# Startup load order and queue placement, plus instruction order inside the attention pipeline step on the tensor and vector engines

A Trainium2 kernel in raw Bass, reviewed for correctness before it was run.

## The reference

~~~python
import numpy as np
import jax
import jax.numpy as jnp
def _softmax(x, axis=-1):
    return jax.nn.softmax(x, axis=axis)
def _gelu(x):
    return jax.nn.gelu(x, approximate=True)
def _silu(x):
    return jax.nn.silu(x)
def _sigmoid(x):
    return jax.nn.sigmoid(x)
def _layernorm(x, axis=-1, eps=1e-05):
    m = jnp.mean(x, axis=axis, keepdims=True)
    v = jnp.var(x, axis=axis, keepdims=True)
    return (x - m) / jnp.sqrt(v + eps)
def _scatter_add(tgt, idx, src, axis=0):
    return tgt.at[idx].add(src)
def _segment_sum(src, seg, n):
    return jax.ops.segment_sum(src, seg, n)
kernel_name = 'mk_seq_postln_d1_jaxref_r8_cfa84f'
def setup_inputs(seed: int=0):
    np.random.seed(seed)
    _w = jnp.asarray
    def _L0_attn_setup():
        import jax, jax.numpy as jnp
        import numpy as np
        D_MODEL = 128
        NUM_HEADS = 16
        HEAD_DIM = D_MODEL // NUM_HEADS
        THETA = 10000.0
        B, T = (4, 256)
        def _cos_sin(seq_len, head_dim, theta):
            freqs = 1.0 / theta ** (jnp.arange(0, head_dim, 2, dtype=jnp.float32) / head_dim)
            t = jnp.arange(seq_len, dtype=jnp.float32)
            angles = jnp.outer(t, freqs)
            return jnp.concatenate([jnp.cos(angles), jnp.sin(angles)], axis=-1)
        def _apply_rope(x, cos_sin):
            x1 = x[..., 0::2]
            x2 = x[..., 1::2]
            half = x.shape[-1] // 2
            cos = cos_sin[:, :half]
            sin = cos_sin[:, half:]
            out = jnp.stack([x1 * cos - x2 * sin, x1 * sin + x2 * cos], axis=-1)
            return out.reshape(x.shape)
        key = jax.random.key(seed)
        k1, k2, k3 = jax.random.split(key, 3)
        x = jax.random.normal(k1, (B, T, D_MODEL), dtype=jnp.float32)
        W_qkv = jax.random.normal(k2, (3 * D_MODEL, D_MODEL), dtype=jnp.float32) * D_MODEL ** (-0.5)
        W_out = jax.random.normal(k3, (D_MODEL, D_MODEL), dtype=jnp.float32) * D_MODEL ** (-0.5)
        return {'x': x, 'W_qkv': W_qkv, 'W_out': W_out}
    _L0_attn_in = _L0_attn_setup()
    def _L0_ffn_setup():
        import jax, jax.numpy as jnp
        import numpy as np
        DIM = 128
        def _reference_tuple_inner(x, W_r, W_k, W_v, mu_r, mu_k):
            B, T, C = x.shape
            x_prev = jnp.concatenate([jnp.zeros((B, 1, C), x.dtype), x[:, :-1, :]], axis=1)
            xr = mu_r * x + (1.0 - mu_r) * x_prev
            xk = mu_k * x + (1.0 - mu_k) * x_prev
            r = jax.nn.sigmoid(jnp.einsum('btc,dc->btd', xr, W_r))
            k = jnp.einsum('btc,dc->btd', xk, W_k)
            k_act = jnp.square(jax.nn.relu(k))
            out = r * jnp.einsum('btc,dc->btd', k_act, W_v)
            new_state = x[:, -1, :]
            return (out, new_state)
        key = jax.random.key(seed)
        ks = jax.random.split(key, 6)
        B, T, C = (8, 256, DIM)
        x = jax.random.normal(ks[0], (B, T, C), dtype=jnp.float32)
        s = 1.0 / np.sqrt(C)
        W_r = jax.random.uniform(ks[1], (C, C), jnp.float32, -s, s)
        W_k = jax.random.uniform(ks[2], (C, C), jnp.float32, -s, s)
        W_v = jax.random.uniform(ks[3], (C, C), jnp.float32, -s, s)
        mu_r = jax.random.uniform(ks[4], (C,), jnp.float32)
        mu_k = jax.random.uniform(ks[5], (C,), jnp.float32)
        return {'x': x, 'W_r': W_r, 'W_k': W_k, 'W_v': W_v, 'mu_r': mu_r, 'mu_k': mu_k}
    _L0_ffn_in = _L0_ffn_setup()
    _d = {'L0_attn_x': _L0_attn_in['x'], 'L0_attn_W_qkv': _L0_attn_in['W_qkv'], 'L0_attn_W_out': _L0_attn_in['W_out'], 'L0_ffn_W_r': _L0_ffn_in['W_r'], 'L0_ffn_W_k': _L0_ffn_in['W_k'], 'L0_ffn_W_v': _L0_ffn_in['W_v'], 'L0_ffn_mu_r': _L0_ffn_in['mu_r'], 'L0_ffn_mu_k': _L0_ffn_in['mu_k']}
    _x0 = _d['L0_attn_x']
    _d['L0_attn_x'] = jax.random.normal(jax.random.fold_in(jax.random.key(seed), 1), (8, 512, 128), dtype=_x0.dtype)
    del _x0
    return _d
def reference(L0_attn_x, L0_attn_W_qkv, L0_attn_W_out, L0_ffn_W_r, L0_ffn_W_k, L0_ffn_W_v, L0_ffn_mu_r, L0_ffn_mu_k):
    def _L0_attn_ref(x, W_qkv, W_out):
        import jax, jax.numpy as jnp
        import numpy as np
        D_MODEL = 128
        NUM_HEADS = 16
        HEAD_DIM = D_MODEL // NUM_HEADS
        THETA = 10000.0
        B, T = (4, 256)
        def _cos_sin(seq_len, head_dim, theta):
            freqs = 1.0 / theta ** (jnp.arange(0, head_dim, 2, dtype=jnp.float32) / head_dim)
            t = jnp.arange(seq_len, dtype=jnp.float32)
            angles = jnp.outer(t, freqs)
            return jnp.concatenate([jnp.cos(angles), jnp.sin(angles)], axis=-1)
        def _apply_rope(x, cos_sin):
            x1 = x[..., 0::2]
            x2 = x[..., 1::2]
            half = x.shape[-1] // 2
            cos = cos_sin[:, :half]
            sin = cos_sin[:, half:]
            out = jnp.stack([x1 * cos - x2 * sin, x1 * sin + x2 * cos], axis=-1)
            return out.reshape(x.shape)
        Bsz, Tlen, _ = x.shape
        qkv = jnp.einsum('bti,oi->bto', x, W_qkv)
        qkv = qkv.reshape(Bsz, Tlen, 3 * NUM_HEADS, HEAD_DIM).transpose(0, 2, 1, 3)
        q, k, v = jnp.split(qkv, 3, axis=1)
        cos_sin = _cos_sin(Tlen, HEAD_DIM, THETA)
        q = _apply_rope(q, cos_sin)
        k = _apply_rope(k, cos_sin)
        scores = jnp.einsum('bhqd,bhkd->bhqk', q, k) / np.sqrt(HEAD_DIM).astype(np.float32)
        causal = jnp.tril(jnp.ones((Tlen, Tlen), dtype=bool))
        scores = jnp.where(causal[None, None], scores, -jnp.inf)
        attn = jax.nn.softmax(scores, axis=-1)
        o = jnp.einsum('bhqk,bhkd->bhqd', attn, v)
        o = o.transpose(0, 2, 1, 3).reshape(Bsz, Tlen, D_MODEL)
        return jnp.einsum('bti,oi->bto', o, W_out)
    def _L0_ffn_ref(x, W_r, W_k, W_v, mu_r, mu_k):
        import jax, jax.numpy as jnp
        import numpy as np
        DIM = 128
        def _reference_tuple_inner(x, W_r, W_k, W_v, mu_r, mu_k):
            B, T, C = x.shape
            x_prev = jnp.concatenate([jnp.zeros((B, 1, C), x.dtype), x[:, :-1, :]], axis=1)
            xr = mu_r * x + (1.0 - mu_r) * x_prev
            xk = mu_k * x + (1.0 - mu_k) * x_prev
            r = jax.nn.sigmoid(jnp.einsum('btc,dc->btd', xr, W_r))
            k = jnp.einsum('btc,dc->btd', xk, W_k)
            k_act = jnp.square(jax.nn.relu(k))
            out = r * jnp.einsum('btc,dc->btd', k_act, W_v)
            new_state = x[:, -1, :]
            return (out, new_state)
        return _reference_tuple_inner(x, W_r, W_k, W_v, mu_r, mu_k)[0]
    x = L0_attn_x
    x = _layernorm(x + _L0_attn_ref(x, L0_attn_W_qkv, L0_attn_W_out), axis=-1)
    x = _layernorm(x + _L0_ffn_ref(x, L0_ffn_W_r, L0_ffn_W_k, L0_ffn_W_v, L0_ffn_mu_r, L0_ffn_mu_k), axis=-1)
    return x
_drawn_inputs = setup_inputs
def setup_inputs(seed=0):
    import zlib
    import numpy as np
    out = dict(_drawn_inputs(seed))
    spreads = {}
    factors = {'L0_ffn_W_r': 3.17, 'L0_ffn_mu_r': 6.286}
    for name, (base, spread) in spreads.items():
        noise = np.random.default_rng([zlib.crc32(name.encode()), seed]).standard_normal(out[name].shape)
        drawn = base * np.exp(spread * noise) if base else spread * noise
        out[name] = jnp.asarray(drawn.astype(out[name].dtype))
    for name, factor in factors.items():
        out[name] = (out[name] * factor).astype(out[name].dtype)
    return out
~~~

## The kernel before

This version passed the check below.

Parts that the change does not touch are left out, as marked.

~~~python
import concourse.bass as bass
from concourse import mybir
from contextlib import ExitStack
B, T, D = 8, 512, 128
H, HD = 16, 8
G = 4
NG = H // G
NB = T // 128
NN = B * NG
PARTS = 3
KR = PARTS * PARTS * HD
KM = KR + PARTS
VW = 32
EPS = 1e-5
NEG = -3.0e38
SCALE = float(HD) ** -0.5
TWO_ONES = 1.0019378662109375
def attention_block(nc, x, x_t, w_q, w_k, w_v, w_out, w_ffn, mu_r, mu_k, rope_cos, rope_sin, eye,
                    q_parts, k_parts, out):
    f32 = mybir.dt.float32
    bf16 = mybir.dt.bfloat16
    ALU = mybir.AluOpType
    ACT = mybir.ActivationFunctionType
    AX = mybir.AxisListType
    out_rows = out.rearrange("(n b) (i p) d -> n p (b i) d", b=2, p=128)
    ctx = ExitStack()
    with ctx:
        def sb(name, shape, dt=f32):
            return ctx.enter_context(nc.sbuf_tensor(name, shape, dt))
        def sem(name):
            return ctx.enter_context(nc.semaphore(name))
        ident = sb("ident", [128, 128])
        ident_b = sb("ident_b", [128, 128], bf16)
        cos = sb("cos", [128, T])
        sin = sb("sin", [128, T])
        wq_t = sb("wq_t", [128, 2, 128])
        wk_t = sb("wk_t", [128, 2, 128])
        wv_t = sb("wv_t", [128, 128])
# ... lines 39 to 42 left out
        z_all = sb("z_all", [128, B * NB, 128])
        v_all = sb("v_all", [128, B * NB, 128])
        stats = sb("stats", [128, B * NB, 6])
        mean = sb("mean", [128, B * NB])
        rstd = sb("rstd", [128, B * NB])
        half = sb("half", [128, B * NB])
        var = sb("var", [128, B * NB])
        std = sb("std", [128, B * NB])
        shift = sb("shift", [128, B * NB])
        xt = sb("xt", [128, 2, T])
        rot_a = sb("rot_a", [128, 2, T])
        rot_b = sb("rot_b", [128, 2, T])
        rot = sb("rot", [128, 2, 2, T])
        rest = sb("rest", [128, 2, T])
        split = sb("split", [128, 2, 2, PARTS, T], bf16)
        qa = sb("qa", [KM, NG, G * T], bf16)
        ka = sb("ka", [KM, NG, G * T], bf16)
        vs = sb("vs", [128, NG, NB, G, VW])
        probs = sb("probs", [128, 2, 10, 512])
        diag = sb("diag", [128, 2, 2 * G, 128])
        nbefore = sb("nbefore", [128, G, NB - 1])
        nmax = sb("nmax", [128, 2, G * NB])
        nmax_rest = sb("nmax_rest", [128, G * NB])
        nsplit = sb("nsplit", [128, 2, 128], bf16)
        nmax_t = sb("nmax_t", [PARTS * G * NB, 2, 128], bf16)
        o_raw = sb("o_raw", [128, T])
        den_inv = sb("den_inv", [128, NB, G])
        o_tok = sb("o_tok", [128, NB, H, HD])
        o_t = sb("o_t", [128, T])
        x1 = sb("x1", [128, 2, NB, 128])
        x1_t = sb("x1_t", [128, 2, T + 1])
        scaled = sb("scaled", [128, 2, T])
        mixed = sb("mixed", [128, 2, 2, T])
        k_relu = sb("k_relu", [128, 2, T])
        k_sq = sb("k_sq", [128, 2, T])
        gate = sb("gate", [128, 2, T])
        gated = o_t
        bank = [ctx.enter_context(nc.psum_tensor(f"bank{i}", [128, 512], f32)) for i in range(2)]
        wide = [ctx.enter_context(nc.psum_tensor(f"wide{i}", [128, 1024], f32)) for i in range(2)]
        ps_o = ctx.enter_context(nc.psum_tensor("ps_o", [128, 512], f32))
        ps_m = ctx.enter_context(nc.psum_tensor("ps_m", [128, 512], f32))
        ps_qk = [wide[0][:, 0:512], wide[0][:, 512:1024], wide[1][:, 0:512], wide[1][:, 512:1024]]
        ps_v = [ps_o, ps_m]
        ps_x1t, ps_fv = bank, [ps_o, ps_m]
        ps_k, ps_r = [wide[s][:, 0:512] for s in range(2)], [wide[s][:, 512:1024] for s in range(2)]
        S = {n: sem(n) for n in (
            "weights_in late_weights_in consts_in rope_in z_in mu_in fills ka_ones ident_cast mu_ready "
            "q_mul qs_mul k_mul ks_mul q_ps qs_ps k_ps ks_ps v_ps v_ready "
            "diag_ps diag_copied diag_masked diag_reduced p1_ready p1_reduced nmax_ready ns_chain ns_ready mt_ps mt_ready "
            "p2_ready exp_done v_slot mask_done av_done o_ready ot_raw_ps den_ready o_normed "
            "otok_ps ot_ready y_ps z_ready z_stats "
            "norm_chain var_ready std_ready x1_ready x1_kept x1_ps x1t_ready scaled "
            "mix_r mix_k fk_ps r_ps relu_done sq_done gate_ready fv_ps gated_done z2_ready "
            "z2_stats shift_ready out_ready out_ready_act out_scaled out_ready_pool stored").split()}
        xt_ld = [sem(f"xt_ld{s}") for s in range(2)]
        rot_done = [sem(f"rot_done_{u}") for u in "qk"]
        hi_done = [sem(f"hi_done_{u}") for u in "qk"]
        rest_done = [sem(f"rest_done_{u}") for u in "qk"]
        mid_done = [sem(f"mid_done_{u}") for u in "qk"]
        lo_done = [sem(f"lo_done_{u}") for u in "qk"]
        parked = [[sem(f"parked_{u}{s}") for s in range(2)] for u in "qk"]
        qk_ld = [sem(f"qk_ld{c}") for c in range(NG)]
        max_ld = [sem(f"max_ld{c}") for c in range(NG)]
        block = ctx.enter_context(nc.Block())
        mul_of = [S["q_mul"], S["qs_mul"], S["k_mul"], S["ks_mul"]]
        ps_of = [S["q_ps"], S["qs_ps"], S["k_ps"], S["ks_ps"]]
        def turns(eng, turn, lead):
            first = 1 if lead < 3 else 0
            last = (B - lead) // 2 if lead >= 3 else B // 2 - 1
            for m in range(-lead, 2 * first):
                turn(m, m // 2, m % 2)
            with eng.Fori(first, last) as i:
                for s in range(2):
                    turn(2 * i + s, i, s)
            for m in range(2 * last, B):
                turn(m, m // 2, m % 2)
        def batch(m, i, s, lead):
            n = m + lead
            if isinstance(n, int) and not 0 <= n < B:
                return None
            return n, i + (s + lead) // 2, (s + lead) % 2
        def after(eng, semaphore, value):
            if not (isinstance(value, int) and value <= 0):
                eng.wait_ge(semaphore, value)
        def groups(eng, step):
            for b in (-1, 0):
                for c in range(NG):
                    step(b, c)
            with eng.Fori(1, B - 1) as b:
                for c in range(NG):
                    step(b, c)
            for c in range(NG):
                step(B - 1, c)
        def ahead(b, c, lead):
            bb, cc = b + (c + lead) // NG, (c + lead) % NG
            n = NG * bb + cc
            if isinstance(n, int) and not 0 <= n < NN:
                return None
            return n, bb, cc
        PARK = (32, 16)
        LOAD = 16 * 2 * PARTS
        BEFORE = [(2, 0, 4, 2), (3, 0, 2, 1), (3, 2, 2, 1), (1, 0, 4, 4)]
        @block.sync
        def _(sp):
            sp.dma_start(wq_t[:, :, :], w_q).then_inc(S["weights_in"], 16)
            sp.dma_start(xt[:, 0, :], x_t[:, 0:T]).then_inc(xt_ld[0], 16)
            sp.dma_start(wk_t[:, :, :], w_k).then_inc(S["weights_in"], 16)
            sp.dma_start(wv_t[:, :], w_v).then_inc(S["weights_in"], 16)
            sp.dma_start(cos[:, :], rope_cos).then_inc(S["rope_in"], 16)
            sp.dma_start(sin[:, :], rope_sin).then_inc(S["rope_in"], 16)
            sp.dma_start(xt[:, 1, :], x_t[:, T:2 * T]).then_inc(xt_ld[1], 16)
            sp.dma_start(ident[:, :], eye).then_inc(S["consts_in"], 16)
            sp.dma_start(wo_t[:, :], w_out).then_inc(S["late_weights_in"], 16)
            sp.dma_start(ffn_t[:, :, :], w_ffn).then_inc(S["late_weights_in"], 16)
            sp.dma_start(mu[:, 0:1], mu_r.rearrange("(p a) -> p a", a=1)).then_inc(S["mu_in"], 16)
            sp.dma_start(mu[:, 1:2], mu_k.rearrange("(p a) -> p a", a=1)).then_inc(S["mu_in"], 16)
            sp.dma_start(z_all[:, :, :], x.rearrange("b (i p) d -> p (b i) d", p=128)).then_inc(S["z_in"], 16)
            def load(n, bb, cc):
                def rows(parts, lo):
                    return parts[bb, lo:lo + PARTS, 32 * cc:32 * cc + 32].rearrange("a (d g) t -> a d (g t)", g=G)
                for r in range(PARTS):
                    sp.dma_start(ka[24 * r:24 * r + 24, cc, :], rows(k_parts, 0)).then_inc(qk_ld[cc], 16)
                    sp.dma_start(qa[24 * r:24 * r + 24, cc, :], rows(q_parts, r)).then_inc(qk_ld[cc], 16)
            def park(m, i, s):
                done, far = batch(m, i, s, 0), batch(m, i, s, 2)
                if done and far:
                    n, ii, ss = far
                    sp.wait_ge(S["v_ps"], n - 1)
                    sp.dma_start(xt[:, ss, :], x_t[:, bass.ds(n * T, T)]).then_inc(xt_ld[ss], 16)
                if isinstance(m, int) and m >= B - 2:
                    if m == B - 2:
                        sp.wait_ge(S["ka_ones"], 1)
                        for u in range(2):
                            sp.wait_ge(parked[u][0], PARK[u])
                    for cc in range(2):
                        load(2 * (m - B + 2) + cc, 0, 2 * (m - B + 2) + cc)
                if done:
                    n, ii, ss = done
                    sp.wait_ge(lo_done[0], n + 1)
                    sp.dma_start(q_parts[n, 0:PARTS].rearrange("a p t -> p a t"),
                                 split[:, 0, ss]).then_inc(parked[0][ss], 16)
                    sp.dma_start(q_parts[n, PARTS:].rearrange("a p t -> p a t"),
                                 split[:, 0, ss, 0:PARTS - 1]).then_inc(parked[0][ss], 16)
                    sp.wait_ge(lo_done[1], n + 1)
                    sp.dma_start(k_parts[n].rearrange("a p t -> p a t"), split[:, 1, ss]).then_inc(parked[1][ss], 16)
            turns(sp, park, 1)
            def feed(b, c):
                g = ahead(b, c, 4)
                if g and not (isinstance(b, int) and b < 0):
                    if isinstance(b, int) and g[0] == NG:
                        for u in range(2):
                            for s in range(2):
                                sp.wait_ge(parked[u][s], PARK[u] * (B // 2))
                    sp.wait_ge(S["p2_ready"], 10 * (g[0] - 3))
                    load(*g)
            groups(sp, feed)
            with sp.Fori(0, B // 2) as i:
                sp.wait_ge(S["out_ready"], i + 1)
                sp.wait_ge(S["out_ready_act"], i + 1)
                sp.wait_ge(S["out_ready_pool"], i + 1)
                sp.dma_start(out_rows[i], z_all[:, bass.ds(2 * i * NB, 2 * NB), :]).then_inc(S["stored"], 16)
            sp.wait_ge(S["stored"], 16 * (B // 2))
        @block.tensor
        def _(pe):
            pe.wait_ge(S["weights_in"], 16 * 3)
            def project(m, i, s):
                new = batch(m, i, s, 1)
                if not new:
                    return
                n, ii, ss = new
                pe.wait_ge(xt_ld[ss], 16 * (ii + 1))
                for a, w in enumerate((wq_t[:, 0, :], wq_t[:, 1, :], wk_t[:, 0, :], wk_t[:, 1, :])):
                    after(pe, mul_of[a], n)
                    pe.matmul(ps_qk[a], w, xt[:, ss, :], start=True, stop=True).then_inc(ps_of[a], 1)
                after(pe, S["v_ready"], n - 1)
                for j in range(NB):
                    mm = pe.matmul(ps_v[ss][:, 128 * j:128 * j + 128], xt[:, ss, 128 * j:128 * j + 128],
                                   wv_t[:, :], start=True, stop=True)
                mm.then_inc(S["v_ps"], 1)
            turns(pe, project, 1)
            for m in mul_of:
                pe.wait_ge(m, B)
            pe.wait_ge(S["v_ready"], B)
            pe.wait_ge(S["ident_cast"], 1)
            pe.wait_ge(S["late_weights_in"], 32)
            def diagonal_tile(g, t):
                n, bb, cc = g
                if t == 0:
                    after(pe, S["p1_reduced"], 4 * n)
                else:
                    pe.wait_ge(S["diag_copied"], 2 * n + 1)
                for i in range(2):
                    for h in range(G):
                        tok = T * h + 128 * (2 * t + i)
                        mm = pe.matmul(wide[1][:, 512 * i + 128 * h:512 * i + 128 * h + 128],
                                       qa[0:KR, cc, tok:tok + 128], ka[0:KR, cc, tok:tok + 128], start=True, stop=True)
                mm.then_inc(S["diag_ps"], 1)
            def before_tile(g, t):
                n, bb, cc = g
                if t == 0:
                    pe.wait_ge(qk_ld[cc], LOAD * (bb + 1))
                    after(pe, S["p1_reduced"], 4 * n - 1)
                elif t == 3:
                    pe.wait_ge(S["diag_copied"], 2 * n + 2)
                else:
                    pe.wait_ge(S["p1_reduced"], 4 * n + t)
                i, g0, heads, per = BEFORE[t]
                keys = 128 * i
                for h in range(heads):
                    at = 512 * (h // per) + keys * (h % per)
                    tok = T * (g0 + h)
                    mm = pe.matmul(wide[t // 3][:, at:at + keys], qa[0:KR, cc, tok + keys:tok + keys + 128],
                                   ka[0:KR, cc, tok:tok + keys], start=True, stop=True)
                mm.then_inc(S["p1_ready"], 1)
            def p2_tile(g, t):
                n, bb, cc = g
                if t == 0:
                    pe.wait_ge(max_ld[cc], 16 * (bb + 1))
                if not (isinstance(n, int) and n == 0 and t < 2):
                    pe.wait_ge(S["exp_done"], 10 * n + t - 1)
                def block_of(h, j, at):
# ... lines 264 to 305 left out
            def step(b, c):
# ... lines 307 to 312 left out
                        diagonal_tile(new, t)
                def p2(t):
                    if scored:
                        p2_tile(scored, t)
                def pv(j):
                    if mult:
                        av(mult, j)
                def max_part():
                    if maxed:
                        if post:
                            after(pe, S["o_normed"], post[0])
                            if c == 0:
                                after(pe, S["z_ready"], post[1])
                        max_transpose(maxed)
                def post_part():
                    if post:
                        if maxed:
                            pe.wait_ge(S["mt_ready"], maxed[0] + 1)
                        else:
                            pe.wait_ge(S["o_normed"], post[0])
                        o_transposes(post)
                def batch_transposes():
                    pe.wait_ge(S["o_normed"], post[0] + 1)
                    for j in range(NB):
                        mm = pe.transpose(ps_m[:, 128 * j:128 * j + 128],
                                          o_tok[:, j].rearrange("p h d -> p (h d)"), ident[:, :])
                    mm.then_inc(S["otok_ps"], 1)
                def batch_projection():
                    pe.wait_ge(S["ot_ready"], post[1] + 1)
                    for j in range(NB):
                        mm = pe.matmul(ps_m[:, 128 * j:128 * j + 128], o_t[:, 128 * j:128 * j + 128],
                                       wo_t[:, :], start=True, stop=True)
                    mm.then_inc(S["y_ps"], 1)
                whole = post and c == NG - 1
                p2(0)
                p1(0)
                p2(1)
                diagonal(0)
                pv(0)
                p2(2)
                p2(3)
                p1(1)
                pv(1)
                max_part()
                p2(4)
                diagonal(1)
                p2(5)
                p1(2)
                pv(3)
                post_part()
                p2(6)
                p2(7)
                p1(3)
                if whole:
                    batch_transposes()
                p2(8)
                pv(2)
                p2(9)
                if whole:
                    batch_projection()
            groups(pe, step)
            pe.wait_ge(S["exp_done"], 10 * NN)
            def channel_mix(m, i, s):
                new, mid, old = (batch(m, i, s, k) for k in (2, 1, 0))
                if isinstance(m, int) and m == -1:
                    pe.wait_ge(S["z_ready"], B)
                if mid:
                    n, _, ss = mid
                    pe.wait_ge(S["mix_k"], n + 1)
                    after(pe, S["relu_done"], n - 1)
                    pe.matmul(ps_k[ss], ffn_t[:, 1, :], mixed[:, ss, 1, :], start=True, stop=True).then_inc(S["fk_ps"], 1)
                if new:
                    n, _, ss = new
                    pe.wait_ge(S["x1_ready"], n + 1)
                    after(pe, S["x1t_ready"], n - 1)
                    for j in range(NB):
                        mm = pe.transpose(ps_x1t[ss][:, 128 * j:128 * j + 128], x1[:, ss, j, :], ident[:, :])
                    mm.then_inc(S["x1_ps"], 1)
                if old:
                    n, _, ss = old
                    pe.wait_ge(S["sq_done"], n + 1)
                    after(pe, S["gated_done"], n - 1)
                    for j in range(NB):
                        mm = pe.matmul(ps_fv[ss][:, 128 * j:128 * j + 128], k_sq[:, ss, 128 * j:128 * j + 128],
                                       ffn_t[:, 2, :], start=True, stop=True)
                    mm.then_inc(S["fv_ps"], 1)
                if mid:
                    n, _, ss = mid
                    pe.wait_ge(S["mix_r"], n + 1)
                    after(pe, S["gate_ready"], n - 1)
                    for j in range(NB):
                        mm = pe.matmul(ps_r[ss][:, 128 * j:128 * j + 128], mixed[:, ss, 0, 128 * j:128 * j + 128],
                                       ffn_t[:, 0, :], start=True, stop=True)
                    mm.then_inc(S["r_ps"], 1)
            turns(pe, channel_mix, 2)
        @block.scalar
        def _(act):
            def copy(dst, src):
                return act.activation(dst, src, ACT.Copy)
            def root(k, lo, hi):
                act.wait_ge(S["var_ready"], k)
                act.activation(std[:, lo * NB:hi * NB], var[:, lo * NB:hi * NB], ACT.Sqrt).then_inc(S["std_ready"], 1)
            def split_parts(m, i, s):
                n, ii, ss = batch(m, i, s, 0)
                def first(u):
                    act.wait_ge(rot_done[u], n + 1)
                    after(act, parked[u][ss], PARK[u] * ii)
                    copy(split[:, u, ss, 0], rot[:, ss, u, :]).then_inc(hi_done[u], 1)
                def second(u):
                    act.wait_ge(rest_done[u], n + 1)
                    copy(split[:, u, ss, 1], rest[:, u, :]).then_inc(mid_done[u], 1)
                first(0)
                second(0)
                first(1)
                act.wait_ge(S["v_ps"], n + 1)
                copy(v_all[:, bass.ds(n * NB, NB), :].rearrange("p i d -> p (i d)"), ps_v[ss][:, :]).then_inc(S["v_ready"], 1)
                second(1)
            turns(act, split_parts, 0)
            def step(b, c):
                new, maxed, scored, mult, post = (ahead(b, c, k) for k in (4, 3, 2, 1, 0))
                def exps(t0, t1):
                    if not scored:
                        return
                    n, bb, cc = scored
                    for t in range(t0, t1):
                        if t == 0 and not (isinstance(n, int) and n < 2):
                            act.wait_ge(S["av_done"], n - 1)
                        act.wait_ge(S["p2_ready"], 10 * n + t + 1)
                        act.activation(probs[:, cc % 2, t, :], bank[t % 2][:, :], ACT.Exp,
                                       scale=SCALE).then_inc(S["exp_done"], 1)
                if isinstance(b, int) and b == B - 1 and c == 2:
                    root(1, 0, B - 1)
                def diagonal_out(h):
                    if new:
                        n = new[0]
                        act.wait_ge(S["diag_ps"], 2 * n + h + 1)
                        after(act, S["diag_reduced"], 2 * n + h - 1)
                        copy(diag[:, h].rearrange("p x k -> p (x k)"), wide[1][:, :]).then_inc(S["diag_copied"], 1)
                exps(0, 2)
                diagonal_out(0)
                exps(2, 5)
                diagonal_out(1)
                exps(5, 6)
                if maxed:
# ... lines 457 to 460 left out
                exps(6, 8)
                if post and c == NG - 1:
                    act.wait_ge(S["otok_ps"], post[1] + 1)
                    act.wait_ge(S["y_ps"], post[1])
# ... lines 465 to 471 left out
            groups(act, step)
            act.wait_ge(S["mu_in"], 32)
            def mix(m, i, s):
                new, mid = (batch(m, i, s, k) for k in (2, 1))
                if isinstance(m, int) and m == -1:
                    root(2, B - 1, B)
                if mid:
# ... lines 479 to 513 left out
        def _(dve):
            dve.memset(vs[:, :, :, :, :], 1.0).then_inc(S["fills"], 1)
            dve.memset(x1_t[:, :, 0:1], 0.0).then_inc(S["fills"], 1)
            dve.memset(nsplit[:, :, :], 0.0).then_inc(S["fills"], 1)
            dve.wait_ge(S["rope_in"], 32)
            def rotate(m, i, s):
                new, old = batch(m, i, s, 1), batch(m, i, s, 0)
                for u in range(2):
# ... lines 522 to 526 left out
                    if new:
                        n = new[0]
                        for a in (2 * u, 2 * u + 1):
                            dve.wait_ge(ps_of[a], n + 1)
                            after(dve, rot_done[u], n)
                            dst, table = ((rot_a, cos), (rot_b, sin))[a % 2]
                            dve.tensor_tensor(dst[:, u, :], ps_qk[a], table[:, :], ALU.mult).then_inc(mul_of[a], 1)
            turns(dve, rotate, 1)
            dve.wait_ge(S["consts_in"], 16)
            dve.tensor_copy(ident_b[:, :], ident[:, :]).then_inc(S["ident_cast"], 1)
            dve.wait_ge(S["mu_in"], 32)
            dve.tensor_scalar(mu_rest[:, :], mu[:, :], -1.0, 1.0, ALU.mult, ALU.add).then_inc(S["mu_ready"], 1)
            def step(b, c):
                new, maxed, post = (ahead(b, c, k) for k in (4, 3, 0))
                def statistics(bb):
                    dve.wait_ge(S["z_ready"], bb + 1)
                    for j in range(NB):
                        dve.bn_stats(stats[:, bass.ds(bb * NB + j, 1), :].rearrange("p a k -> p (a k)"),
                                     z_all[:, bass.ds(bb * NB + j, 1), :].rearrange("p a d -> p (a d)")).then_inc(S["z_stats"], 1)
                def reduce(t):
                    n, bb, cc = new
                    if t == 0:
                        after(dve, S["nmax_ready"], n)
                    dve.wait_ge(S["p1_ready"], 4 * n + t + 1)
                    i, g0, heads, per = BEFORE[t]
                    keys = 128 * i
                    src = wide[t // 3][:, :].rearrange("p (k n) -> p k n", n=512)[:, :, 0:keys]
                    if per > 1:
                        src = wide[t // 3][:, 0:keys * heads].rearrange("p (h m) -> p h m", m=keys)
                    dve.tensor_reduce(nbefore[:, g0:g0 + heads, i - 1], src, AX.X, ALU.max,
                                      negate=True).then_inc(S["p1_reduced"], 1)
                def reduce_diagonal(h):
                    n, bb, cc = new
                    if h == 0 and not (isinstance(n, int) and n < 2):
                        dve.wait_ge(S["ns_ready"], n - 1)
                    dve.wait_ge(S["diag_masked"], 2 * n + h + 1)
                    dst = nmax[:, cc % 2, :].rearrange("p (g i) -> p i g", i=NB)[:, 2 * h:2 * h + 2, :]
                    dve.tensor_reduce(dst, diag[:, h].rearrange("p (i g) k -> p i g k", i=2), AX.X, ALU.max,
                                      negate=True).then_inc(S["diag_reduced"], 1)
                def combine():
                    n, bb, cc = new
                    dve.wait_ge(S["p1_reduced"], 4 * n + 4)
                    dve.wait_ge(S["diag_reduced"], 2 * n + 2)
                    both = nmax[:, cc % 2, :].rearrange("p (g i) -> p g i", i=NB)[:, :, 1:]
                    dve.tensor_tensor(both, both, nbefore[:, :, :], ALU.min).then_inc(S["nmax_ready"], 1)
                if new:
                    reduce(0)
                    reduce(1)
                if maxed:
                    n, bb, cc = maxed
                    dve.wait_ge(S["mt_ps"], n + 1)
                    if not (isinstance(n, int) and n < 2):
                        b2, c2 = bb + (cc - 2) // NG, (cc - 2) % NG
                        dve.wait_ge(max_ld[c2], 16 * (b2 + 1))
                    dve.tensor_copy(nmax_t[:, cc % 2, :], ps_m[0:PARTS * G * NB, 0:64].bitcast(bf16)).then_inc(S["mt_ready"], 1)
                if c == 0 and not (isinstance(b, int) and b < 1):
                    statistics(b - 1)
                if new:
                    reduce_diagonal(0)
                    reduce(2)
                if post:
                    n, bb, cc = post
                    o = ps_m[:, :].rearrange("p (j g w) -> p j g w", j=NB, g=G)
                    dve.wait_ge(S["ot_raw_ps"], n + 1)
                    dve.wait_ge(S["o_normed"], n)
                    dve.wait_ge(S["otok_ps"], bb)
                    dve.reciprocal(den_inv[:, :, :], o[:, :, :, HD]).then_inc(S["den_ready"], 1)
                    dve.wait_ge(S["den_ready"], n + 1)
                    dve.tensor_tensor(o_tok[:, :, G * cc:G * cc + G, :], o[:, :, :, 0:HD],
                                      den_inv[:, :, :].unsqueeze(3).to_broadcast((128, NB, G, HD)), ALU.mult).then_inc(S["o_normed"], 1)
                if new:
                    reduce(3)
                    reduce_diagonal(1)
                    combine()
                if isinstance(b, int) and b == B - 1:
                    if c == 1:
                        dve.wait_ge(S["z_stats"], (B - 1) * NB)
                        variances(0, B - 1)
                    if c == 2:
                        inverse_roots(1, 0, B - 1)
                    if c == 3:
                        mix(-3, -2, 1)
                if post and c == NG - 1:
                    bb = post[1]
                    if isinstance(bb, int) and bb == 0 or not isinstance(bb, int):
                        dve.wait_ge(S["z_in"], 16)
                    dve.wait_ge(S["y_ps"], bb + 1)
                    z = z_all[:, bass.ds(bb * NB, NB), :]
                    dve.tensor_tensor(z, ps_m[:, :].rearrange("p (i d) -> p i d", i=NB), z, ALU.add).then_inc(S["z_ready"], 1)
                    if isinstance(bb, int) and bb == B - 1:
                        statistics(bb)
            chain = [0]
            def link(ins):
                chain[0] += 1
                ins.then_inc(S["norm_chain"], 1)
                dve.wait_ge(S["norm_chain"], chain[0])
            def variances(lo, hi):
                at = slice(lo * NB, hi * NB)
                m_even, q_even, m_odd, q_odd = (stats[:, at, a] for a in (1, 2, 4, 5))
                h, v = half[:, at], var[:, at]
                link(dve.tensor_tensor(h, m_even, m_odd, ALU.subtract))
                link(dve.tensor_scalar(h, h, 0.5, None, ALU.mult))
                link(dve.tensor_tensor(mean[:, at], h, m_odd, ALU.add))
# ... lines 630 to 644 left out
            def mix(m, i, s):
                new, mid, old, summed = (batch(m, i, s, k) for k in (3, 2, 1, 0))
                def mixed_input(a, name, nth):
# ... lines 648 to 650 left out
                    dve.scalar_tensor_tensor(out=mixed[:, ss, a, :], in0=x1_t[:, ss, 0:T],
                                             scalar=mu_rest[:, a:a + 1], in1=scaled[:, a, :],
                                             op0=ALU.mult, op1=ALU.add).then_inc(S[name], 1)
                if isinstance(m, int) and m == -2:
                    dve.wait_ge(S["z_stats"], B * NB)
                    variances(B - 1, B)
                if isinstance(m, int) and m == -1:
                    inverse_roots(2, B - 1, B)
                if isinstance(m, int) and m == B - 2:
                    dve.wait_ge(S["z2_stats"], (B - 2) * NB)
                    variances(0, B - 2)
# ... lines 662 to 684 left out
            groups(dve, step)
            dve.wait_ge(S["mu_ready"], 1)
            def mix_rest(m, i, s):
                if not (isinstance(m, int) and m == -3):
                    mix(m, i, s)
            turns(dve, mix_rest, 3)
# ... lines 691 to 704 left out
        def _(pool):
            def wait(semaphore, value):
                pool.wait_ge(semaphore, value)
                pool.nop(nofuse=True)
            pool.memset(ka[64:KM, :, :].bitcast(f32), TWO_ONES).then_inc(S["ka_ones"], 1)
            pool.wait_ge(S["ka_ones"], 1)
            def rotate(m, i, s):
                new, old = batch(m, i, s, 1), batch(m, i, s, 0)
# ... lines 713 to 724 left out
            pool.wait_ge(S["v_ready"], B)
            pool.wait_ge(S["fills"], 3)
            def step(b, c):
                new, maxed, scored = (ahead(b, c, k) for k in (4, 3, 2))
                if new:
                    n, bb, cc = new
                    if not (isinstance(n, int) and n < 4):
                        wait(S["av_done"], n - 3)
                    src = v_all[:, bass.ds(bb * NB, NB), 32 * cc:32 * cc + 32].rearrange("p j (g d) -> p j g d", g=G)
                    pool.tensor_copy(vs[:, cc, :, :, 0:HD], src).then_inc(S["v_slot"], 1)
                if maxed:
                    n, bb, cc = maxed
                    nm, rest_, parts = nmax[:, cc % 2, :], nmax_rest[:, :], nsplit[:, cc % 2, :]
                    wait(S["nmax_ready"], n + 1)
                    if not (isinstance(n, int) and n < 2):
                        wait(S["mt_ps"], n - 1)
                    pool.tensor_copy(parts[:, 0:16], nm).then_inc(S["ns_chain"], 1)
# ... lines 742 to 798 left out
def shape_constants():
# ... lines 800 to 802 left out
    d_of_row = np.arange(128) // G % HD
    cos = np.cos(angles).T[d_of_row // 2]
    sin = np.sin(angles).T[d_of_row // 2] * np.where(d_of_row % 2, 1.0, -1.0)[:, None]
    eye = np.eye(128)
    return {n: np.ascontiguousarray(a, dtype=np.float32)
            for n, a in (("rope_cos", cos), ("rope_sin", sin), ("eye", eye))}
def kernel(L0_attn_x, L0_attn_W_qkv, L0_attn_W_out, L0_ffn_W_r, L0_ffn_W_k, L0_ffn_W_v, L0_ffn_mu_r, L0_ffn_mu_k):
    import numpy as _np
# ... lines 811 to 819 left out
    given = [("x", L0_attn_x), ("x_t", _np.asarray(L0_attn_x).reshape(B * T, D).T),
             ("w_q", wq[rows].transpose(2, 0, 1)), ("w_k", wk[rows].transpose(2, 0, 1)), ("w_v", wv.T),
             ("w_out", _np.asarray(L0_attn_W_out).T),
             ("w_ffn", _np.stack([_np.asarray(L0_ffn_W_r).T, _np.asarray(L0_ffn_W_k).T,
                                  _np.asarray(L0_ffn_W_v).T], axis=1)),
             ("mu_r", L0_ffn_mu_r), ("mu_k", L0_ffn_mu_k)]
    for name, a in given + list(shape_constants().items()):
        a = _np.ascontiguousarray(a)
        arrays[f"in_{name}"] = a
        args.append(nc.dram_tensor(f"in_{name}", a.shape, _mybir.dt.from_np(a.dtype), kind="ExternalInput").ap())
    for name, parts in (("q_parts", 2 * PARTS - 1), ("k_parts", PARTS)):
        args.append(nc.dram_tensor(name, (B, parts, 128, T), _mybir.dt.bfloat16, kind="Internal").ap())
    args.append(nc.dram_tensor("out_0", (B, T, D), _mybir.dt.float32, kind="ExternalOutput").ap())
# ... lines 833 to 836 left out
~~~

## The change

The change shortens the start of the kernel and smooths the steady state. The query weights get their own semaphore, so the first two projections can start before the key and value weights land. The rotary tables are issued from the scalar engine's queue so that they no longer sit between the early loads on the sync queue. Within a pipeline step, the small value product `pv(3)` moves ahead of the score tiles `p2(5)` and `p1(2)` on the tensor engine, and the layer-norm statistics of the finished batch move ahead of the vector engine's wait for the transposed maxima.

~~~diff
--- before.py
+++ after.py
@@ -85,9 +85,9 @@
         ps_v = [ps_o, ps_m]
         ps_x1t, ps_fv = bank, [ps_o, ps_m]
         ps_k, ps_r = [wide[s][:, 0:512] for s in range(2)], [wide[s][:, 512:1024] for s in range(2)]
         S = {n: sem(n) for n in (
-            "weights_in late_weights_in consts_in rope_in z_in mu_in fills ka_ones ident_cast mu_ready "
+            "w_q_in weights_in late_weights_in consts_in rope_in z_in mu_in fills ka_ones ident_cast mu_ready "
             "q_mul qs_mul k_mul ks_mul q_ps qs_ps k_ps ks_ps v_ps v_ready "
             "diag_ps diag_copied diag_masked diag_reduced p1_ready p1_reduced nmax_ready ns_chain ns_ready mt_ps mt_ready "
             "p2_ready exp_done v_slot mask_done av_done o_ready ot_raw_ps den_ready o_normed "
             "otok_ps ot_ready y_ps z_ready z_stats "
@@ -143,14 +143,12 @@
         LOAD = 16 * 2 * PARTS
         BEFORE = [(2, 0, 4, 2), (3, 0, 2, 1), (3, 2, 2, 1), (1, 0, 4, 4)]
         @block.sync
         def _(sp):
-            sp.dma_start(wq_t[:, :, :], w_q).then_inc(S["weights_in"], 16)
+            sp.dma_start(wq_t[:, :, :], w_q).then_inc(S["w_q_in"], 16)
             sp.dma_start(xt[:, 0, :], x_t[:, 0:T]).then_inc(xt_ld[0], 16)
             sp.dma_start(wk_t[:, :, :], w_k).then_inc(S["weights_in"], 16)
             sp.dma_start(wv_t[:, :], w_v).then_inc(S["weights_in"], 16)
-            sp.dma_start(cos[:, :], rope_cos).then_inc(S["rope_in"], 16)
-            sp.dma_start(sin[:, :], rope_sin).then_inc(S["rope_in"], 16)
             sp.dma_start(xt[:, 1, :], x_t[:, T:2 * T]).then_inc(xt_ld[1], 16)
             sp.dma_start(ident[:, :], eye).then_inc(S["consts_in"], 16)
             sp.dma_start(wo_t[:, :], w_out).then_inc(S["late_weights_in"], 16)
             sp.dma_start(ffn_t[:, :, :], w_ffn).then_inc(S["late_weights_in"], 16)
@@ -203,16 +201,18 @@
                 sp.dma_start(out_rows[i], z_all[:, bass.ds(2 * i * NB, 2 * NB), :]).then_inc(S["stored"], 16)
             sp.wait_ge(S["stored"], 16 * (B // 2))
         @block.tensor
         def _(pe):
-            pe.wait_ge(S["weights_in"], 16 * 3)
+            pe.wait_ge(S["w_q_in"], 16)
             def project(m, i, s):
                 new = batch(m, i, s, 1)
                 if not new:
                     return
                 n, ii, ss = new
                 pe.wait_ge(xt_ld[ss], 16 * (ii + 1))
                 for a, w in enumerate((wq_t[:, 0, :], wq_t[:, 1, :], wk_t[:, 0, :], wk_t[:, 1, :])):
+                    if isinstance(n, int) and n == 0 and a == 2:
+                        pe.wait_ge(S["weights_in"], 32)
                     after(pe, mul_of[a], n)
                     pe.matmul(ps_qk[a], w, xt[:, ss, :], start=True, stop=True).then_inc(ps_of[a], 1)
                 after(pe, S["v_ready"], n - 1)
                 for j in range(NB):
@@ -355,11 +355,11 @@
                 pv(1)
                 max_part()
                 p2(4)
                 diagonal(1)
+                pv(3)
                 p2(5)
                 p1(2)
-                pv(3)
                 post_part()
                 p2(6)
                 p2(7)
                 p1(3)
@@ -406,8 +406,10 @@
                     mm.then_inc(S["r_ps"], 1)
             turns(pe, channel_mix, 2)
         @block.scalar
         def _(act):
+            act.dma_start(cos[:, :], rope_cos).then_inc(S["rope_in"], 16)
+            act.dma_start(sin[:, :], rope_sin).then_inc(S["rope_in"], 16)
             def copy(dst, src):
                 return act.activation(dst, src, ACT.Copy)
             def root(k, lo, hi):
                 act.wait_ge(S["var_ready"], k)
@@ -571,17 +573,17 @@
                     dve.tensor_tensor(both, both, nbefore[:, :, :], ALU.min).then_inc(S["nmax_ready"], 1)
                 if new:
                     reduce(0)
                     reduce(1)
+                if c == 0 and not (isinstance(b, int) and b < 1):
+                    statistics(b - 1)
                 if maxed:
                     n, bb, cc = maxed
                     dve.wait_ge(S["mt_ps"], n + 1)
                     if not (isinstance(n, int) and n < 2):
                         b2, c2 = bb + (cc - 2) // NG, (cc - 2) % NG
                         dve.wait_ge(max_ld[c2], 16 * (b2 + 1))
                     dve.tensor_copy(nmax_t[:, cc % 2, :], ps_m[0:PARTS * G * NB, 0:64].bitcast(bf16)).then_inc(S["mt_ready"], 1)
-                if c == 0 and not (isinstance(b, int) and b < 1):
-                    statistics(b - 1)
                 if new:
                     reduce_diagonal(0)
                     reduce(2)
                 if post:
~~~

## The check

The check is the build for the chip, then a run in the instruction-level simulator with its race detector on. The run must end, and the outputs must be finite and agree with the reference within bounds. The ways it can end:

A. it passes
B. a data race: two accesses to the same memory (SBUF, PSUM or DRAM) that nothing orders, a PSUM bank conflict among them
C. a semaphore race: a wait that different increments can meet, or an increment or clear that is not ordered with a wait and can change what the wait sees
D. deadlock or hang: instructions wait on each other for ever, whether the build finds the cycle, the simulator stops, or the run times out
E. NaN or inf turns up in an output or on the way
F. wrong values: finite, but they differ from the reference by more than the check allows
G. a read of memory that was never written or still holds another tile's data, or an access out of bounds
H. the build refuses the kernel: no space, an operand or instruction that the hardware rules do not allow, or a check of the builder such as low-precision accumulation
I. the chip stops the program with an error

## The review, before the run

The edit makes three kinds of change: semaphore splitting at startup, a DMA queue move, and two reorderings inside `step`.

**Startup weights.** `wq_t` has one writer, now counted by `w_q_in`, and the tensor engine waits for the full 16. `weights_in` now collects two DMAs (`wk_t`, `wv_t`), and the new wait asks for 32, the full count, so no partial arrival can satisfy it.
- The wait is emitted only if `n` is the Python integer 0. `turns(pe, project, 1)` unrolls m = -1, 0, 1. At m = -1, `batch` gives n = 0, ii = -1 + (1+1)//2 = 0 and ss = 0, so the wait is emitted.
- It precedes a = 2, the first use of `wk_t`, and therefore all uses of `wv_t`. Inside the `Fori`, `isinstance` short-circuits.
- A leftover wait for 48 would hang. The visible code has none, and only the tensor engine reads these weights.

**Rotary tables.** `cos` and `sin` are written by two DMAs issued first in the scalar stream, with nothing ahead of them. Both add 16 to `rope_in`. The vector engine keeps `dve.wait_ge(S["rope_in"], 32)` before `rotate`. The Trainium skill's page "DMA: Bandwidth & Descriptors" allows plain loads from ACT as hardware-generated DMAs, and only the full completion count means that data has landed. Both points hold.

**Semaphore budget.** There are 71 named entries plus 24 in lists, about 95 of the 256 on the core, of which some are reserved.

**`pv(3)` moved ahead of `p2(5)` and `p1(2)`.** This place deserves the least trust, because the body of `av` is not shown. Call the step's groups post = k, mult = k+1, scored = k+2, maxed = k+3, new = k+4.
- Order among the value products is still 0, 1, 3, 2. The accumulation into the output bank and whichever product carries the last increment are unchanged. No other visible tensor work in this phase targets `ps_o`; the score tiles use `bank` and `wide`, and the transposes use `ps_m`.
- Exponentials: `p2(1)` waits `exp_done` ≥ 10(k+2), so all ten tiles of k+1 are finished before `pv(0)`.
- Masks: the pool step uses leads 4, 3 and 2 only, so k+1 was masked in the pool's previous step. That step's visible waits (`av_done`, `nmax_ready`, `mt_ps`) are met by tensor and vector work of earlier steps. Its masking should need only scalar work of the previous step. No cycle runs through this step's `p2(5)` or `p1(2)`.
- Hidden reliance on the waits that used to precede `pv(3)`: at b = 7, c = 2, new, maxed and scored are 34, 33 and 32, all out of range, while mult is 31. There `p2`, `p1`, `diagonal` and `max_part` emit nothing, so `pv(3)` already directly followed `pv(1)` in the version that passed under the race detector. `av` therefore evidently carries its own ordering.
- Reuse: `probs` is rewritten after `av_done` ≥ n-1 and `vs` after `av_done` ≥ n-3. With the product order unchanged, those counts still cover `pv(3)`.

**Statistics moved earlier on the vector engine.** `statistics(b - 1)` waits `z_ready` ≥ b. The vector engine itself raises that at the end of step (b-1, 3), before this point in its own order, so the wait cannot block on later work.
- It reads `z_all` and writes `stats`; neither is touched by the `nmax_t` copy it now precedes.
- Counts stay NB per batch. `variances(0, B - 1)` at (7, 1) needs 28 and gets statistics for batches 0 to 6 by (7, 0).
- The `mt_ready` increment is only delayed. The tensor engine's `post_part` waits for it, and nothing in `statistics` depends on `post_part`.

**Bank conflicts.** Each read of `wide`, `bank` or `ps_m` by another engine keeps its existing handshake. The skill page "PSUM — Partial Sum Buffer" makes a shared bank and quadrant the hazard, and no new pair arises.

**Shapes, dtypes and numerics.** No operand, shape, dtype or arithmetic changes, and the accumulation order is the same.

Chances: A 94, B 2, C 1, D 1.5, E 0.2, F 0.5, G 0.3, H 0.4, I 0.1.

Forecast: A

## The result

The version passed the check.

## Which parts matter

Each of these was run through the same check:

- the change without its part at lines 147 to 152 (from `sp.dma_start(wq_t[:, :, :], w_q).then_inc(S["weights_in"], 16)`) of the kernel before: failed with a data race ("RaceCondition: Single-core race (core 0) / WRITE(cos) without proper synchronization with prior op WRITE(cos) that updates rope_in to 16, but this WRITE only waited on rope_in >= 0. Both are SDMA packets (numbered per (queue, engine) ring, over the whole run, in the order their producers registered them): prior is packets on HWDGE queue of Activation (qActDynamicHW) engines 0,1,2,3,4,5,6,7,8,9,10,11,12,13,14,15 (#0 on engine 0); current is packets on HWDGE queue of SP (qSPDynamicHW) engines 0,1,2,3,4,5,6,7,8,9,10,11,12,13,14,15 (#4 on engine 0): differen")
- the change without its part at lines 207 to 207 (from `pe.wait_ge(S["weights_in"], 16 * 3)`) of the kernel before: deadlocked ("DeadlockException: Deadlock detected! / simulate(): machine quiescent with 20 timeline(s) still parked — deadlock: /   core 0 I-1949: parked on SemWait { wait: SyncWait { sync_type: semaphore, id: 173, ant_name: Some("rot_done_q"), wait_mode: sem_ge_imm, wait_value: Some(1), wait_reg: None }, receive_overhead_ns: 8 }")
- the change without its part at lines 410 to 410 (from `def copy(dst, src):`) of the kernel before: deadlocked ("DeadlockException: Deadlock detected! / simulate(): machine quiescent with 47 timeline(s) still parked — deadlock: /   core 0 I-1947: parked on SemWait { wait: SyncWait { sync_type: semaphore, id: 173, ant_name: Some("rot_done_q"), wait_mode: sem_ge_imm, wait_value: Some(1), wait_reg: None }, receive_overhead_ns: 8 }")

## Why

The startup edits hold because each semaphore still has a matching producer and full count. Three left-out runs show that the load, queue and first-wait edits are one unit.

**Query weights.** `wq_t` is written by one DMA that adds 16 to `w_q_in`, and the tensor engine opens with `pe.wait_ge(S["w_q_in"], 16)`. `weights_in` now collects only `wk_t` and `wv_t`, 32 in all.
- With the old wait for 48 put back, the run deadlocked.
- In code order, the tensor engine's wait stands before its first projection, so no `ps_of` semaphore rises.
- The vector engine then stays at `dve.wait_ge(ps_of[a], n + 1)`.
- The printed waiter is on `rot_done_q` at 1. That matches the scalar engine's `act.wait_ge(rot_done[u], n + 1)` at n = 0. The line that raises `rot_done` is left out.

**Key and value weights.** The new `pe.wait_ge(S["weights_in"], 32)` must be emitted before the first read of `wk_t`.
- `turns(pe, project, 1)` starts at m = -1, where `batch` gives n = 0 as a Python integer, so the guard fires.
- The wait precedes a = 2 and all four `wv_t` products.
- Dropping it, or waiting for 16, would let a matmul start before a weight had landed (not run). With two DMAs on one semaphore, 16 does not say that either one has landed.

**Rotary tables.** The two loads now open the scalar stream and add 32 to `rope_in`. The vector engine waits for 32 before `rotate`.
- Without the new scalar loads, `rope_in` has no producer. The vector engine stops at that wait, which stands before its first multiply, and the scalar engine's first `rot_done` wait follows from it. That run deadlocked.
- Without the sync-engine edits, both queues load `cos`. The detector reported "WRITE(cos) without proper synchronization with prior op WRITE(cos)". `rope_in` would then collect 64, so a wait for 32 would no longer name particular loads.
- That same run leaves `w_q_in` without a producer, so the tensor engine would also have stuck. The race was reported first.

**Statistics earlier on the vector engine.** `statistics(b - 1)` runs at c = 0 and waits for `z_ready` at b.
- The vector engine raises that value itself at the end of step (b-1, 3), earlier in its own order.
- The block touches `z_all` and `stats`, which the `nmax_t` copy does not use.
- Statistics for batches 0 to 6 are issued by step (7, 0), giving the 28 increments that step (7, 1) needs.
- Placed before the add that produces that batch's `z_ready`, the engine would wait on its own later instruction (not run).

**`pv(3)` earlier on the tensor engine.** The products keep the order 0, 1, 3, 2.
- With the multiplied group k+1 and the scored group k+2, `p2(1)` waits for `exp_done` at 10(k+2). All ten exponentials of k+1 are therefore done before `pv(0)`, when both groups exist.
- `pv(3)` needs nothing visible from `p2(5)` or `p1(2)` of its step.
- The body of `av`, the mask code and the attention phase's reader of `ps_o` are left out.

**What is not settled.** The two reorderings and the `weights_in` wait at a = 2 have no run of their own. For them the evidence is the pass of the whole version. No run shows that the change makes the kernel faster.

## On a chip

The pass does not show that the start is shorter on a chip. The skill page on DMA says that loads issued from the sync and scalar engines share the same 16 DMA engines and interleave, so moving `cos` and `sin` may save only sequencer issue time. Nothing shown times the two reorderings.

## The review in hindsight

The forecast was right. At startup, the deciding step was counting producers against waits: 16 on `w_q_in`, 32 on `weights_in`, 32 on `rope_in`, with the n = 0 guard traced to m = -1. "A leftover wait for 48 would hang" was then confirmed by a run.

For the reorderings, the deciding steps were that `z_ready` comes from the vector engine's own earlier step, and that `pv(3)` needs nothing visible made by the instructions it passes.

One inference was stronger than its ground: "`av` therefore evidently carries its own ordering". The tail trip counted there, b = 7 and c = 2, shows only that `pv(3)` was ordered without the intervening waits in that trip. Waits inside the unseen `av` could differ by trip. The review did call this the least trusted place, and the pass agrees with its forecast, though it does not show what `av` waits for.

## What to carry to other kernels

When DMAs are split over new semaphores or moved to another engine's queue, recount every producer and every wait together: the left-out runs show that half of such an edit deadlocks or loads the same tile twice. When DMAs in flight together share a semaphore, wait for a value that counts all of them in full, because the skill page on DMA says that an intermediate value does not tell which bytes have landed. When a guarded wait is emitted only for one trip, trace the unrolled start to see that it fires before the first read.
